# A change to a kernel

A Trainium2 kernel in raw Bass. Each change is traced through the code before it is run; then its result is given, and at the end why.

## The inputs

The reference program's inputs, by name, type and shape:

~~~text
x: float32 [6250, 128]
src: int32 [106250]
dst: int32 [106250]
edge_attr_64: float32 [106250, 64]
edge_type_16: int32 [106250]
edge_weight: float32 [106250]
L0_gnn_k_w: float32 [4, 32, 32]
L0_gnn_q_w: float32 [4, 32, 32]
L0_gnn_v_w: float32 [4, 32, 32]
L0_gnn_wk1_w: float32 [32, 64]
L0_gnn_wk1_b: float32 [32]
L0_gnn_wk2_w: float32 [32, 32]
L0_gnn_wk2_b: float32 [32]
L0_gnn_wkl_w: float32 [32, 32]
L0_gnn_wkl_b: float32 [32]
L0_gnn_wv1_w: float32 [32, 64]
L0_gnn_wv1_b: float32 [32]
L0_gnn_wv2_w: float32 [32, 32]
L0_gnn_wv2_b: float32 [32]
L0_gnn_wvl_w: float32 [32, 32]
L0_gnn_wvl_b: float32 [32]
L0_gnn_out_w: float32 [128, 128]
L0_gnn_out_b: float32 [128]
L0_gnn_ln1_g: float32 [128]
L0_gnn_ln1_b: float32 [128]
L0_gnn_ln2_g: float32 [128]
L0_gnn_ln2_b: float32 [128]
L1_gnn_Wp: float32 [128, 128]
L1_gnn_bp: float32 [128]
L1_gnn_W0: float32 [128, 128]
L1_gnn_b0: float32 [128]
L1_gnn_W1: float32 [128, 128]
L1_gnn_b1: float32 [128]
L1_gnn_W2: float32 [128, 128]
L1_gnn_b2: float32 [128]
L2_gnn_W1: float32 [128, 128]
L2_gnn_b1: float32 [128]
L2_gnn_W2: float32 [128, 128]
L2_gnn_b2: float32 [128]
L3_gnn_weight: float32 [8, 128, 128]
L3_gnn_alpha: float32 [16, 8]
L3_gnn_bias: float32 [128]
L3_gnn_w_self: float32 [128, 128]
L3_gnn_ln_gamma: float32 [128]
L3_gnn_ln_beta: float32 [128]
~~~

## The kernel

This version passes the check below. Parts that the changes do not touch are left out, as marked.

~~~python
from contextlib import ExitStack
import numpy as np
import concourse.bass as bass
from concourse import mybir
F32 = mybir.dt.float32
I32 = mybir.dt.int32
BF16 = mybir.dt.bfloat16
U32 = mybir.dt.uint32
ALU = mybir.AluOpType
ACT = mybir.ActivationFunctionType
AX = mybir.AxisListType.X
P = 128
LN_EPS = 1e-5
BIG = 1.0e38
HALF = 4
SLOTS = 2 * HALF
# ... lines 17 to 32 left out
    def at(self, v):
        return self.base + v
    def past(self, v):
        self.base += v
def build(nc, I, out):
    N, D = I["x"].shape
# ... lines 39 to 42 left out
    NB = N // PU
# ... lines 44 to 47 left out
    T = E - (P - 1) * STRIDE
# ... lines 49 to 51 left out
    TS = -(-(T + NB) // P) * P
    ITS = TS // SLOTS
    TI = TS + HALF
    NR = P * TS
# ... lines 56 to 60 left out
    def sb(ctx, name, shape, dt=F32):
        names[0] += 1
        return ctx.enter_context(nc.sbuf_tensor(f"{name}_{names[0]}", shape, dt))
    def ps(ctx, name, shape, dt=F32):
        names[0] += 1
        return ctx.enter_context(nc.psum_tensor(f"{name}_{names[0]}", shape, dt))
# ... lines 67 to 70 left out
    def linker(eng, s):
        def link(ins):
            s.past(1)
            ins.then_inc(s.h, 1)
            eng.wait_ge(s.h, s.base)
        return link
# ... lines 77 to 80 left out
    u_d = dram("u_d", (P, TS * D))
# ... lines 82 to 84 left out
    with top:
        ring = {name: sem(name) for name in RING_SEMS}
        s_v = sem("dve_chain")
        s_a = sem("act_chain")
        s_p = sem("pool_chain")
# ... lines 90 to 98 left out
        ioh = sb(top, "ioh", [P, P])
        ident = sb(top, "ident", [P, P])
        ones = sb(top, "ones", [P, P])
# ... lines 102 to 104 left out
        X = sb(top, "X", [P, NB, D])
        gdst_i = sb(top, "gdst_i", [P, TI], I32)
        realS = sb(top, "realS", [P, TS])
        keyT = sb(top, "keyT", [P, TS // P, P])
# ... lines 109 to 111 left out
        wD, wS = sb(top, "wD", [P, TS]), sb(top, "wS", [P, TS])
        locD, locS = sb(top, "locD", [P, TS]), sb(top, "locS", [P, TS])
        firstD, firstS = sb(top, "firstD", [1, TS], I32), sb(top, "firstS", [1, TS], I32)
# ... lines 115 to 119 left out
        def bc_mid(ap2, n):
            return ap2.unsqueeze(1).to_broadcast([ap2.shape[0], n, ap2.shape[1]])
        def bc_last(ap2, n):
            return ap2.unsqueeze(2).to_broadcast([ap2.shape[0], ap2.shape[1], n])
        def over(ap1, width):
            return bass.AP(ap1.tensor, 0, [[STRIDE * width, P], [1, T * width]])
        raw = ExitStack()
        srcf, dstf = sb(raw, "srcf", [P, TI]), sb(raw, "dstf", [P, TI])
        wf, relf = sb(raw, "wf", [P, TI]), sb(raw, "relf", [P, TI])
        real = sb(raw, "real", [P, TI])
        with ExitStack() as c:
# ... lines 131 to 139 left out
            def _(sp):
                for r in ring.values():
                    sp.sem_inc(r.h, AHEAD)
# ... lines 143 to 146 left out
                sp.dma_start(wf[:, 0:T], over(I["edge_weight"], 1)).then_inc(s_ld.h, 16)
# ... lines 148 to 151 left out
            def _(pool):
                link = linker(pool, s_p)
                link(nc.gpsimd.memset(ident[:, :], 0.0))
                link(nc.gpsimd.affine_select(out=ident[:, :], in_=ident[:, :], compare_op=ALU.not_equal, fill=1.0,
# ... lines 156 to 158 left out
                link(nc.gpsimd.iota(ioh[:, :], [[1, P]], base=0, channel_multiplier=0,
# ... lines 160 to 163 left out
            def _(dve):
                link = linker(dve, s_v)
                dve.memset(ones[:, :], 1.0)
                dve.memset(epsc[:, :], LN_EPS)
                dve.memset(halfc[:, :], 0.5)
                dve.memset(wf[:, T:TI], 0.0)
                dve.memset(X[:, :, :], 0.0).then_inc(s_x1.h, 1)
                dve.wait_ge(s_ld.h, 80)
                dve.wait_ge(s_p.h, 5)
                link(dve.tensor_scalar(own[:, :], own[:, :], float(N), None, ALU.min))
                link(dve.tensor_scalar(last[:, :], trash[:, :], float(N + P - 1), None, ALU.is_equal))
                link(dve.tensor_scalar(nlast[:, :], last[:, :], -float(N), float(N), ALU.mult, ALU.add))
                for raw_i, keyf in ((isrc, srcf), (idst, dstf)):
                    link(dve.tensor_copy(keyf[:, 0:T], raw_i[:, :]))
                    link(dve.tensor_scalar(keyf[:, STRIDE:T], keyf[:, STRIDE:T], last[:, 0:1], nlast[:, 0:1],
                                           ALU.mult, ALU.add))
                    link(dve.memset(keyf[:, T:TI], float(N)))
                    link(dve.tensor_copy(keyf[:, T:T + NB], own[:, :]))
                link(dve.tensor_scalar(wf[:, STRIDE:T], wf[:, STRIDE:T], last[:, 0:1], None, ALU.mult))
# ... lines 183 to 187 left out
                link(dve.scalar_tensor_tensor(relf[:, :], dstf[:, :], float(NT), relf[:, :], ALU.mult, ALU.add))
            s_ld.past(80)
            s_x1.past(1)
        s_diag = ring["diag_ready"]
        s_bc = ring["keys_broadcast"]
        s_oh = ring["onehots_ready"]
        s_ohT = ring["onehots_transposed"]
        s_ohc = ring["transposes_kept"]
        s_upd = ring["counts_updated"]
        s_cur = ring["counts_kept"]
        s_look = ring["lookups_ready"]
        s_bef = ring["ranks_ready"]
        s_pos = ring["positions_ready"]
# ... lines 201 to 205 left out
        def carry():
            nc.gpsimd.sem_inc(s_went.h, 1)
        def set_bounds(pool, *tables):
            bound.clear()
            for t in tables:
                if t.shape[0] not in bound:
                    bound[t.shape[0]] = pool.to_reg(t.shape[0] - 1)
        def gather(dst, table, idx, s):
            nc.gpsimd.indirect_dma_start(dst, None, table, bass.IndirectOffsetOnAxis(ap=idx.bitcast(U32), axis=0),
                                         bounds_check=bound[table.shape[0]], oob_is_err=True).then_inc(s.h, 16)
        def scatter(table, idx, src, s, add=True):
            nc.gpsimd.indirect_dma_start(table, bass.IndirectOffsetOnAxis(ap=idx.bitcast(U32), axis=0), src, None,
                                         bounds_check=bound[table.shape[0]], oob_is_err=True,
                                         **({"compute_op": ALU.add} if add else {})).then_inc(s.h, 16)
        def digits(dve, link, keyf, hi, lo, tf, ti):
            link(dve.tensor_scalar(tf[:, :], keyf[:, :], 1.0 / NB, None, ALU.mult))
            link(dve.tensor_copy(ti[:, :], tf[:, :]))
            link(dve.tensor_copy(hi[:, :], ti[:, :]))
            link(dve.scalar_tensor_tensor(lo[:, :], hi[:, :], -float(NB), keyf[:, :], ALU.mult, ALU.add))
            link(dve.tensor_scalar(tf[:, :], lo[:, :], 0.0, None, ALU.is_lt))
            link(dve.tensor_tensor(hi[:, :], hi[:, :], tf[:, :], ALU.subtract))
            link(dve.scalar_tensor_tensor(lo[:, :], tf[:, :], float(NB), lo[:, :], ALU.mult, ALU.add))
            link(dve.tensor_scalar(tf[:, :], lo[:, :], float(NB), None, ALU.is_ge))
            link(dve.tensor_tensor(hi[:, :], hi[:, :], tf[:, :], ALU.add))
# ... lines 230 to 245 stand in the diff
                slot = sb(c, "slot", [P, 2, HALF, rec.shape[1]])
                cur = sb(c, "cur", [P, 2, NB])
                pre, pre2 = sb(c, "pre", [P, NB]), sb(c, "pre2", [P, NB])
                tot, posf = sb(c, "tot", [P, 1]), sb(c, "posf", [P, HALF])
# ... lines 250 to 263 stand in the diff
                    @block.vector
# ... lines 265 to 270 stand in the diff
                        with dve.Fori(0, ITS) as i:
# ... lines 272 to 286 stand in the diff
                            link(dve.tensor_copy(wsum[:, :], pcur[:, 0:NB]))
                        dve.tensor_reduce(tot[:, :], cnt[:, :], AX, ALU.add).then_inc(s_x1.h, 1)
                        link(dve.tensor_copy(pre[:, :], cnt[:, :]))
                        a, b, step = pre, pre2, 1
                        while step < NB:
                            link(dve.tensor_copy(b[:, 0:step], a[:, 0:step]))
                            link(dve.tensor_tensor(b[:, step:NB], a[:, step:NB], a[:, 0:NB - step], ALU.add))
                            a, b, step = b, a, 2 * step
                        link(dve.tensor_tensor(a[:, :], a[:, :], cnt[:, :], ALU.subtract))
                        dve.wait_ge(s_t.h, s_t.at(2))
                        link(dve.tensor_copy(tot[:, :], pbase[:, 0:1]))
                        link(dve.tensor_scalar(cur[:, 1, :], a[:, :], tot[:, 0:1], None, ALU.add))
                    @block.tensor
                    def _(pe):
                        pe.wait_ge(s_x4.h, s_x4.at(1))
                        for q in (pcnt, pcur):
                            nc.tensor.matmul(q[:, 0:NB], zero[:, :], zero[:, 0:NB], start=True, stop=False,
                                             skip_group_check=True)
                        with pe.Fori(0, ITS) as i:
                            for h in range(2):
                                pe.wait_ge(s_oh.h, s_oh.at(i * 2 + h + 1))
                                for u in range(HALF):
                                    ins = nc.tensor.matmul(pcnt[:, 0:NB], ohh[:, h, u, :], ohl[:, h, u, :],
                                                           start=False, stop=False, skip_group_check=True)
                                    if wsum is not None:
                                        ins = nc.tensor.matmul(pcur[:, 0:NB], ohh[:, h, u, :], ohw[:, h, u, :],
                                                               start=False, stop=False, skip_group_check=True)
                                ins.then_inc(s_upd.h, 1)
                        nc.tensor.matmul(pcur[:, 0:NB], zero[:, :], zero[:, 0:NB], start=False, stop=True,
                                         skip_group_check=True)
                        nc.tensor.matmul(pcnt[:, 0:NB], zero[:, :], zero[:, 0:NB], start=False, stop=True,
                                         skip_group_check=True).then_inc(s_t.h, 1)
                        pe.wait_ge(s_x1.h, s_x1.at(1))
                        pe.wait_ge(s_p.h, s_p.base)
                        nc.tensor.matmul(pbase[:, 0:1], triu[:, :], tot[:, :], start=True,
                                         stop=True).then_inc(s_t.h, 1)
                    s_x1.past(1)
                    s_x4.past(1)
# ... lines 325 to 366 stand in the diff
                                    dve.wait_ge(s.h, s.at(16 * i))
                                dve.tensor_copy(pos_i[:, h, :], posf[:, :]).then_inc(s_pos.h, 1)
# ... lines 369 to 416 stand in the diff
                            return
                        for a, b in ((0, T // SLOTS), (T // SLOTS, ITS)):
                            with sp.Fori(a, b) as i:
                                for h in range(2):
                                    for u in range(HALF):
                                        s = scattered[h * HALF + u]
                                        sp.wait_ge(s.h, s.at(16 * i))
                                    sp.dma_start(slot[:, h, :, 4:RW],
                                                 attributes[:, bass.ds((i * SLOTS + h * HALF - a * SLOTS) * EC,
                                                                       HALF * EC)]
                                                 .rearrange("p (u d) -> p u d", d=EC)).then_inc(attr_landed[h].h, 16)
                    @block.gpsimd
                    def _(pool):
                        set_bounds(pool, rec)
                        with pool.Fori(0, ITS) as i:
                            for h in range(2):
                                c0 = i * SLOTS + h * HALF
                                pool.wait_ge(s_pos.h, s_pos.at(i * 2 + h + 1))
                                pool.tensor_copy(slot[:, h, :, 0:4], recs[:, bass.ds(c0, HALF), :]).then_inc(s_p.h, 1)
                                pool.wait_ge(s_p.h, s_p.at(i * 2 + h + 1))
                                if attributes is not None:
                                    pool.wait_ge(attr_landed[h].h, attr_landed[h].at(i * 16 + 16))
                                carry()
                                for u in range(HALF):
                                    scatter(rec, pos_i[:, h, u:u + 1], slot[:, h, u, :], scattered[h * HALF + u],
# ... lines 442 to 451 stand in the diff
                        for h in range(2):
                            attr_landed[h].past(16 * ITS)
        attr_landed = [sem(f"attr{h}_landed") for h in range(2)]
        s_cmp = ring["previous_positions_ready"]
        sort_stage(srcf, (relf, wf, srcf, real), rec_s, scount, degs, over(I["edge_attr_64"], EC))
        sort_stage(dstf, (srcf, wf, dstf, real), rec_d, degd, None)
        raw.close()
        def sorted_lists(rec, gidx, weight, local, first, flag=None, keyrows=None):
            NBK, w = TS // P, rec.shape[1]
            outs = [gidx, weight, None] + ([flag] if flag is not None else [])
            nf = len(outs)
            with ExitStack() as c:
                rows = sb(c, "rows", [P, 2, P, w])
                key = sb(c, "key", [P, TS])
                pt = ps(c, "pt", [P, 2, 512])
                pk = ps(c, "pk", [P, 2, 512])
                block = c.enter_context(nc.Block())
                outs[2] = key
                @block.sync
                def _(sp):
                    for k in range(NBK):
                        if k >= 2:
                            sp.wait_ge(s_x1.h, s_x1.at(k - 1))
                        sp.dma_start(rows[:, k % 2, :, :].rearrange("t p f -> t (p f)"),
# ... lines 476 to 478 left out
                def _(pe):
                    for k in range(NBK):
# ... lines 481 to 483 left out
                        for f in range(nf):
                            ins = nc.tensor.transpose(pt[:, k % 2, f * P:(f + 1) * P], rows[:, k % 2, :, f],
                                                      ident[:, :])
                        ins.then_inc(s_t.h, 1)
                        pe.wait_ge(s_x1.h, s_x1.at(k + 1))
                        nc.tensor.matmul(pk[:, k % 2, 0:P], ones[0:1, :], key[0:1, k * P:(k + 1) * P], start=True,
                                         stop=True).then_inc(s_x2.h, 1)
                @block.vector
                def _(dve):
                    link = linker(dve, s_v)
                    link(dve.memset(gidx[:, :], 0))
                    for k in range(NBK):
                        cols = slice(k * P, (k + 1) * P)
                        dve.wait_ge(s_t.h, s_t.at(k + 1))
                        if keyrows is not None:
                            dve.tensor_copy(keyrows[:, k, :], rows[:, k % 2, :, 2])
                        for f, o in enumerate(outs):
                            ins = dve.tensor_copy(o[:, cols], pt[:, k % 2, f * P:(f + 1) * P])
                        ins.then_inc(s_x1.h, 1)
                        dve.wait_ge(s_x1.h, s_x1.at(k + 1))
                        dve.tensor_copy(first[:, cols], key[0:1, cols])
                        dve.wait_ge(s_x2.h, s_x2.at(k + 1))
                        link(dve.tensor_tensor(local[:, cols], key[:, cols], pk[:, k % 2, 0:P], ALU.subtract))
                    if flag is not None:
# ... lines 508 to 519 left out
        V = sb(top, "V", [P, NB, D])
        def ln_dve(dve, link, act_req, act_done, src, dst):
            link(dve.tensor_reduce(red[:, :], src[:, :, :], AX, ALU.add))
            link(dve.tensor_scalar(red[:, :], red[:, :], 1.0 / D, None, ALU.mult))
            link(dve.tensor_tensor(src[:, :, :], src[:, :, :], bc_last(red[:, :], D), ALU.subtract))
            link(dve.tensor_tensor(dst[:, :, :], src[:, :, :], src[:, :, :], ALU.mult))
            link(dve.tensor_reduce(red[:, :], dst[:, :, :], AX, ALU.add))
            dve.tensor_scalar(red[:, :], red[:, :], 1.0 / D, LN_EPS, ALU.mult, ALU.add).then_inc(act_req.h, 1)
# ... lines 528 to 531 left out
            link(dve.tensor_tensor(dst[:, :, :], src[:, :, :], bc_last(red[:, :], D), ALU.mult))
# ... lines 533 to 538 left out
        def dve_stage(body, rows=(), n_ln=0, act_extra=None):
            with ExitStack() as c:
# ... lines 541 to 550 left out
                def _(dve):
                    link = linker(dve, s_v)
# ... lines 553 to 561 left out
        def node_mm(src, weights):
            steps = NB // GB
            with ExitStack() as c:
# ... lines 565 to 568 left out
                pT = ps(c, "pT", [P, 2, 4, P])
                pO = ps(c, "pO", [P, GB, 512])
# ... lines 571 to 574 left out
                def _(dve):
                    with dve.Fori(0, steps) as i:
                        dve.wait_ge(s_tr.h, s_tr.at(i))
                        dve.tensor_copy(xb[:, :, :], src[:, bass.ds(i * GB, GB), :]).then_inc(s_blk.h, 1)
                @block.tensor
                def _(pe):
                    with pe.Fori(0, steps) as i:
                        pe.wait_ge(s_blk.h, s_blk.at(i + 1))
                        pe.wait_ge(s_trc.h, s_trc.at(i))
                        for g in range(GB):
                            ins = nc.tensor.transpose(pT[:, g // 4, g % 4, :], xb[:, g, :], ident[:, :])
# ... lines 586 to 594 left out
                def _(act):
                    with act.Fori(0, steps) as i:
                        act.wait_ge(s_tr.h, s_tr.at(i + 1))
                        act.wait_ge(s_mm.h, s_mm.at(i * nw))
                        nc.scalar.activation(xT[:, 0:4, :], pT[:, 0, :, :], ACT.Copy)
                        nc.scalar.activation(xT[:, 4:5, :], pT[:, 1, 0:1, :], ACT.Copy).then_inc(s_trc.h, 1)
                        for k, (rhs, dst, func, dr) in enumerate(weights):
# ... lines 602 to 608 left out
                            else:
                                nc.scalar.activation(dst[:, bass.ds(i * GB, GB), :], pO[:, :, 0:w],
                                                     func).then_inc(s_ev.h, 1)
                @block.sync
                def _(sp):
                    if not any(is_dram):
                        return
                    with sp.Fori(0, steps) as i:
                        for k, (rhs, dst, func, dr) in enumerate(weights):
                            if dr:
                                w = rhs.shape[1]
                                sp.wait_ge(s_ev.h, s_ev.at(i * nw + k + 1))
                                sp.dma_start(dst[:, bass.ds(i * GB, GB), :], stage[:, :, 0:w]).then_inc(s_st.h, 16)
# ... lines 622 to 642 left out
        def window_sum(table, gidx, weight, local, first, dst):
            with ExitStack() as c:
# ... lines 645 to 648 left out
                pw = ps(c, "pw", [P, 2, HALF, P])
                with nc.Block() as block:
                    @block.scalar
                    def _(act):
                        with act.Fori(0, ITS) as i:
                            for h in range(2):
                                for u in range(HALF):
                                    act.wait_ge(g_landed[h * HALF + u].h, g_landed[h * HALF + u].at(i * 16))
                                nc.scalar.activation(gi[:, h, :], gidx[:, bass.ds(i * SLOTS + h * HALF, HALF)],
                                                     ACT.Copy).then_inc(s_ix[h].h, 1)
# ... lines 659 to 680 left out
                    def _(dve):
                        link = linker(dve, s_v)
                        link(dve.memset(resT[:, :], 0.0))
                        def onehots(c0, h):
                            for u in range(HALF):
                                col = bass.ds(c0 + u, 1)
                                if weight is None:
                                    ins = dve.tensor_scalar(oh[:, h, u, :], ioh[:, :], local[:, col], None,
                                                            ALU.is_equal)
                                else:
                                    ins = dve.tensor_scalar(oh[:, h, u, :], ioh[:, :], local[:, col],
                                                            weight[:, col], ALU.is_equal, ALU.mult)
                            ins.then_inc(s_eq.h, 1)
                        with dve.Fori(0, ITS) as i:
                            for h in range(2):
                                dve.wait_ge(s_cmb.h, s_cmb.at(i * 2 + h - 1))
                                onehots(i * SLOTS + h * HALF, h)
                            for h in range(2):
                                n = i * 2 + h
                                _, keys = nc.values_load_multi_w_load_instructions(
                                    first[0:1, bass.ds(i * SLOTS + h * HALF, HALF)], engines=(mybir.EngineType.DVE,),
                                    min_val=0, max_val=N)
                                dve.wait_ge(s_cmb.h, s_cmb.at(n + 1))
                                for u, k in enumerate(keys):
                                    dve.wait_ge(s_stg.h, s_stg.at(n * HALF + u))
                                    at_k = resT[:, bass.ds(k, P)]
# ... lines 707 to 715 left out
        def turn_back(c, resT, dst):
# ... lines 717 to 719 left out
            pT = ps(c, "pT", [P, 2, 4, P])
            with nc.Block() as block:
                @block.vector
                def _(dve):
                    with dve.Fori(0, steps) as i:
                        dve.wait_ge(s_tr.h, s_tr.at(i))
                        dve.tensor_copy(xb[:, :, :],
                                        resT[:, :].rearrange("f (p b) -> f b p", b=NB)[:, bass.ds(i * GB, GB), :])\
                            .then_inc(s_blk.h, 1)
                @block.tensor
                def _(pe):
                    with pe.Fori(0, steps) as i:
                        pe.wait_ge(s_blk.h, s_blk.at(i + 1))
                        pe.wait_ge(s_trc.h, s_trc.at(i))
                        if R < P:
                            pe.sem_inc(s_went.h, 1)
                        for g in range(GB):
                            ins = nc.tensor.transpose(pT[:, g // 4, g % 4, 0:R], xb[:, g, :], ident[0:R, 0:R])
                        ins.then_inc(s_tr.h, 1)
                @block.scalar
                def _(act):
                    with act.Fori(0, steps) as i:
                        act.wait_ge(s_tr.h, s_tr.at(i + 1))
                        nc.scalar.activation(dst[:, bass.ds(i * GB, 4), :], pT[:, 0, :, 0:R], ACT.Copy)
                        nc.scalar.activation(dst[:, bass.ds(i * GB + 4, 1), :], pT[:, 1, 0:1, 0:R],
                                             ACT.Copy).then_inc(s_trc.h, 1)
# ... lines 746 to 758 left out
        with ExitStack() as c:
# ... lines 760 to 764 left out
            pw = ps(c, "pw", [P, 4, 512])
# ... lines 766 to 768 left out
            def _(dve):
                link = linker(dve, s_v)
# ... lines 771 to 776 left out
                for b in range(NBAS):
                    dst = rel if b == 0 else wtmp[:, :, :]
                    link(dve.tensor_tensor(dst, bc_mid(wbas[:, b, :], NT), bc_last(alf[:, :, b], D), ALU.mult))
# ... lines 780 to 821 left out
            def _(pe):
                pe.wait_ge(s_ld.h, s_ld.at(16 * n_w))
                nc.tensor.matmul(pw[:, 0, 0:QW], qn[:, :], ql[:, :], start=True, stop=True).then_inc(s_t.h, 1)
                for k in range(3):
                    nc.tensor.transpose(pw[:, 1 + k, 0:D], nat[k][:, :], ident[:, :]).then_inc(s_t.h, 1)
# ... lines 827 to 830 left out
        def affine(dve, link, t, k_mul, k_add):
            if k_mul is not None:
                link(dve.tensor_tensor(t[:, :, :], t[:, :, :], bc_mid(rowb[:, k_mul, :], NB), ALU.mult))
            link(dve.tensor_tensor(t[:, :, :], t[:, :, :], bc_mid(rowb[:, k_add, :], NB), ALU.add))
# ... lines 835 to 839 left out
        node_mm(Y, [(w_kv[:, :], nodes(kv_t), ACT.Copy, True), (w_q[:, :], nodes(q_t), ACT.Copy, True)])
# ... lines 841 to 852 left out
        qkA, ringU, ringR = carve(Y, (TS, NH), (2, HALF, D), (2, HALF, D))
# ... lines 854 to 865 left out
        with ExitStack() as c:
            gk = sb(c, "gk", [P, 2, HALF], I32)
            KV, Qw, at = carve(Z, (2, HALF, 2 * D), (2, HALF, QW), (2, HALF, EC))
            U, t1, t2, ohT = carve(V, (2, HALF, D), (HALF, D), (HALF, D), (2, HALF, P))
            ohb = sb(c, "ohb", [P, 2, HALF, P], BF16)
            identb = sb(c, "identb", [P, P], BF16)
            aT = sb(c, "aT", [2 * EC, 2, HALF // 2 * P])
            sa, se, sl, sr, hid = [sb(c, n, [4 * KH, HALF // 2 * P]) for n in ("sa", "se", "sl", "sr", "hid")]
            pA, pH = ps(c, "pA", [2 * EC, 4, P]), ps(c, "pH", [4 * KH, 512])
            pW = ps(c, "pW", [P, 8, 2 * KH])
            pOT = ps(c, "pOT", [P, 8, P], BF16)
            pQ = ps(c, "pQ", [P, HALF, 256])
            block = c.enter_context(nc.Block())
            @block.sync
            def _(sp):
                with sp.Fori(0, ITS) as i:
                    for h in range(2):
                        c0 = i * SLOTS + h * HALF
                        sp.wait_ge(s_aT.h, s_aT.at(i * 2 + h - 1))
                        sp.dma_start(at[:, h, :, :],
                                     rec_s.rearrange("(t p) f -> p t f", p=P)[:, bass.ds(c0, HALF), 4:RW])\
                            .then_inc(attr_landed[h].h, 16)
                        _, keys = nc.values_load_multi_w_load_instructions(
                            firstS[0:1, bass.ds(c0, HALF)], engines=(mybir.EngineType.SP,), min_val=0, max_val=N)
                        sp.wait_ge(s_lookq.h, s_lookq.at(i * 2 + h - 1))
                        for u, k in enumerate(keys):
                            sp.dma_start(Qw[:, h, u, :], q_t[bass.ds(k, P), :]).then_inc(g2_landed[h * HALF + u].h, 16)
                    for h in range(2):
                        sp.wait_ge(s_u.h, s_u.at(i * 2 + h + 1))
                        sp.dma_start(u_d[:, bass.ds((i * SLOTS + h * HALF) * D, HALF * D)],
# ... lines 896 to 909 left out
            def _(act):
                act.preload_act_table_set("natural_log_exp_and_others")
                with act.Fori(0, ITS) as i:
                    for h in range(2):
                        for u in range(HALF):
                            act.wait_ge(g_landed[h * HALF + u].h, g_landed[h * HALF + u].at(16 * i))
                        nc.scalar.activation(gk[:, h, :], gdst_i[:, bass.ds(i * SLOTS + h * HALF, HALF)],
                                             ACT.Copy).then_inc(s_ix[h].h, 1)
                        n = i * 2 + h
                        act.wait_ge(s_ohT.h, s_ohT.at(n + 1))
                        act.wait_ge(s_lookq.h, s_lookq.at(n - 1))
                        nc.scalar.activation(ohT[:, h, :, :], pOT[:, 0:HALF, :], ACT.Copy).then_inc(s_ohc.h, 1)
                        act.wait_ge(s_aT.h, s_aT.at(n + 1))
                        act.wait_ge(s_hid.h, s_hid.at(n - 1))
                        nc.scalar.activation(aT[:, h, :], pA[:, 0:HALF // 2, :].rearrange("p u q -> p (u q)"),
                                             ACT.Copy).then_inc(s_aTc.h, 1)
# ... lines 926 to 936 left out
            def _(pe):
                with pe.Fori(0, ITS) as i:
                    for h in range(2):
                        n = i * 2 + h
                        pe.wait_ge(s_oh.h, s_oh.at(n + 1))
                        pe.wait_ge(s_ohc.h, s_ohc.at(n))
                        for u in range(HALF):
                            ins = nc.tensor.transpose(pOT[:, u, :], ohb[:, h, u, :], identb[:, :])
                        ins.then_inc(s_ohT.h, 1)
                        pe.wait_ge(attr_landed[h].h, attr_landed[h].at(i * 16 + 16))
                        pe.wait_ge(s_aTc.h, s_aTc.at(n))
                        for g in range(HALF // 2):
                            ins = nc.tensor.transpose(pA[:, g, :],
                                                      at[:, h, 2 * g:2 * g + 2, :].rearrange("p u d -> p (u d)"),
                                                      ident[:, :])
# ... lines 952 to 956 left out
                        pe.wait_ge(s_ohc.h, s_ohc.at(n + 1))
                        pe.wait_ge(s_u.h, s_u.at(n))
                        for u in range(HALF):
                            pe.wait_ge(g2_landed[h * HALF + u].h, g2_landed[h * HALF + u].at(16 * i + 16))
                            ins = nc.tensor.matmul(pQ[:, u, 0:QW], ohT[:, h, u, :], Qw[:, h, u, :], start=True,
# ... lines 962 to 964 left out
                        for g in range(HALF // 2):
                            o = pW[:, 2 * g:2 * g + 2, :].rearrange("p u k -> p (u k)")
                            nc.tensor.matmul(o, hid[:, g * P:(g + 1) * P], w2[:, :], start=True, stop=False)
                            ins = nc.tensor.matmul(o, ones[0:1, :], b2[:, :], start=False, stop=True)
                        ins.then_inc(s_W.h, 1)
            @block.vector
            def _(dve):
                link0 = linker(dve, s_v)
                link0(dve.tensor_copy(identb[:, :], ident[:, :]))
                with dve.Fori(0, ITS) as i:
                    for h in range(2):
                        n = i * 2 + h
                        def link(ins, j):
                            ins.then_inc(s_v.h, 1)
                            dve.wait_ge(s_v.h, s_v.at(n * 4 + j))
                        dve.wait_ge(s_ohT.h, s_ohT.at(n - 1))
                        for u in range(HALF):
                            ins = dve.tensor_scalar(ohb[:, h, u, :], ioh[:, :],
                                                    locS[:, bass.ds(i * SLOTS + h * HALF + u, 1)], None, ALU.is_equal)
                        ins.then_inc(s_oh.h, 1)
# ... lines 985 to 994 left out
                        link(dve.tensor_tensor(t1[:, :, :], KV[:, h, :, 0:D], pQ[:, :, 0:D], ALU.mult), 1)
                        dve.wait_ge(s_W.h, s_W.at(n + 1))
                        for u in range(HALF):
                            ins = dve.tensor_tensor(t2[:, u, :].rearrange("p (h k) -> p h k", h=NH),
                                                    t1[:, u, :].rearrange("p (h k) -> p h k", h=NH),
                                                    bc_mid(pW[:, u, 0:KH], NH), ALU.mult)
                        link(ins, 2)
                        scores = qkA[:, bass.ds(i * SLOTS + h * HALF, HALF), :]
                        link(dve.tensor_reduce(scores, t2[:, :, :].rearrange("p u (h k) -> p u h k", h=NH), AX,
# ... lines 1004 to 1006 left out
                        for u in range(HALF):
                            ins = dve.tensor_tensor(U[:, h, u, :].rearrange("p (h k) -> p h k", h=NH),
                                                    KV[:, h, u, D:2 * D].rearrange("p (h k) -> p h k", h=NH),
                                                    bc_mid(pW[:, u, KH:2 * KH], NH), ALU.mult)
                        ins.then_inc(s_u.h, 1)
            for s in (s_aT, s_aTc, s_hid, s_lg, s_rel, s_hr, s_W, s_u, s_oh, s_ohT, s_ohc, s_lookq):
                s.past(2 * ITS)
            s_a.past(4 * ITS)
            s_v.past(8 * ITS)
# ... lines 1016 to 1022 left out
        NBK = TS // P
        with ExitStack() as c:
# ... lines 1025 to 1031 left out
            G = sb(c, "G", [NH, TS])
            KF, KL = sb(c, "KF", [NH, TS]), sb(c, "KL", [NH, TS])
            C = sb(c, "C", [NH, TS])
            g1, g2 = sb(c, "g1", [NH, TS]), sb(c, "g2", [NH, TS])
            CT = sb(c, "CT", [P, NBK, NH])
            pS = ps(c, "pS", [P, 2, HALF, P])
            pR = ps(c, "pR", [P, 2, 512])
            block = c.enter_context(nc.Block())
            def across(pe, src, n):
                pe.wait_ge(s_x1.h, s_x1.at(n))
                for k in range(NBK):
                    ins = nc.tensor.transpose(pR[0:NH, k // 4, (k % 4) * P:(k % 4 + 1) * P], src[:, k, :],
                                              ident[:, :])
                ins.then_inc(s_x2.h, 1)
            def back(pe, n):
                pe.wait_ge(s_x1.h, s_x1.at(n))
                for k in range(NBK):
                    ins = nc.tensor.transpose(pR[:, 0, k * NH:(k + 1) * NH], C[:, k * P:(k + 1) * P],
                                              ident[0:NH, 0:NH])
                ins.then_inc(s_x2.h, 1)
            @block.tensor
            def _(pe):
                pe.wait_ge(s_x3.h, s_x3.at(1))
                for k in range(NBK):
                    if k >= 2:
                        pe.wait_ge(s_x3.h, s_x3.at(k))
                    for h in range(NH):
                        ins = nc.tensor.transpose(pS[:, k % 2, h, :], qkA[:, k * P:(k + 1) * P, h], ident[:, :])
# ... lines 1060 to 1066 left out
                for k in range(NBK):
                    pe.wait_ge(s_x4.h, s_x4.at(max(1, k)))
                    for h in range(NH):
                        ins = nc.tensor.transpose(pS[:, k % 2, h, :], F[:, k, h, :], ident[:, :])
                    ins.then_inc(s_t.h, 1)
            @block.vector
            def _(dve):
                link = linker(dve, s_v)
                r4 = bc_last(realS[:, :], NH)
                t4 = tmp[:, :, :, :].rearrange("t k h p -> t (k h p)").rearrange("p (t h) -> p t h", h=NH)
                link(dve.tensor_tensor(qkA[:, :, :], qkA[:, :, :], r4, ALU.mult))
# ... lines 1078 to 1101 left out
                def signal():
                    dve.sem_inc(s_x1.h, 1)
# ... lines 1104 to 1110 left out
                for a, edge, key, left in ((F, P - 1, KL, True), (B, 0, KF, False)):
# ... lines 1112 to 1115 left out
                    while s < TS:
                        lo, hi = slice(0, TS - s), slice(s, TS)
# ... lines 1118 to 1155 left out
        with ExitStack() as c:
# ... lines 1157 to 1161 left out
            with nc.Block() as block:
# ... lines 1163 to 1171 left out
                def _(pool):
                    with pool.Fori(0, ITS) as i:
                        for h in range(2):
# ... lines 1175 to 1178 left out
                            nc.gpsimd.tensor_tensor(ringR[:, h, :, :].rearrange("p u (h k) -> p (u h) k", h=NH),
                                                    ringU[:, h, :, :].rearrange("p u (h k) -> p (u h) k", h=NH),
                                                    bc_last(ex[:, h, :, :].rearrange("p u h -> p (u h)"), KH),
                                                    ALU.mult).then_inc(s_row.h, 1)
                @block.scalar
                def _(act):
                    with act.Fori(0, ITS) as i:
                        for h in range(2):
                            c0 = i * SLOTS + h * HALF
# ... lines 1188 to 1363 left out
~~~

## The check

Each version is built for the chip and then run in the instruction-level simulator with its race detector on. The run must end, and the outputs must be finite and agree with the reference within bounds. A version can fail by a data race, a semaphore race, a deadlock, NaN or inf, wrong values, a read of memory that it has not written, or a refusal by the build. The simulator fills memory that was never written with NaN and refuses most reads of bytes that still belong to an earlier tile.

## Change 1, to the kernel above

~~~diff
--- before.py
+++ after.py
@@ -230,16 +230,19 @@
             link(dve.scalar_tensor_tensor(lo[:, :], tf[:, :], -float(NB), lo[:, :], ALU.mult, ALU.add))
         def sort_stage(keyf, fields, rec, cnt, wsum, attributes=None):
             with ExitStack() as c:
-                tri = sb(c, "tri", [P, P])
+                ahead = sb(c, "ahead", [P, HALF, P])
+                tri = ahead[:, HALF - 1, :]
                 triu = sb(c, "triu", [P, P])
                 hi, lo = sb(c, "hi", [P, TI]), sb(c, "lo", [P, TI])
                 ti, tf = sb(c, "ti", [P, TI], I32), sb(c, "tf", [P, TI])
-                before = sb(c, "before", [P, TS])
-                prev = sb(c, "prev", [P, TS])
+                before = sb(c, "before", [P, HALF])
+                prev = sb(c, "prev", [P, HALF])
                 recs = sb(c, "recs", [P, TS, 4])
                 diag = sb(c, "diag", [P, 2, HALF, P])
-                junk = sb(c, "junk", [P, 2, HALF, P])
-                junk2 = sb(c, "junk2", [P, 2, HALF, NB])
+                same = sb(c, "same", [P, HALF * (HALF + 1) // 2 * P])
+                looked = sb(c, "looked", [P, HALF, NB])
+                ohhb, ohlb = sb(c, "ohhb", [P, 2, HALF, P], BF16), sb(c, "ohlb", [P, 2, HALF, NB], BF16)
+                identb = sb(c, "identb", [P, P], BF16)
                 ohh = sb(c, "ohh", [P, 2, HALF, P])
                 ohl, ohw = sb(c, "ohl", [P, 2, HALF, NB]), sb(c, "ohw", [P, 2, HALF, NB])
                 ohT = sb(c, "ohT", [P, 2, HALF, P])
@@ -250,14 +253,20 @@
                 pos_i = sb(c, "pos_i", [P, 2, HALF], I32)
                 zero = sb(c, "zero", [P, P])
                 pcnt, pcur, pbase = ps(c, "pcnt", [P, 512]), ps(c, "pcur", [P, 512]), ps(c, "pbase", [P, 512])
-                pbc, poT, plk = ps(c, "pbc", [P, HALF, P]), ps(c, "poT", [P, HALF, P]), ps(c, "plk", [P, 2, 512])
+                pbc, poT = ps(c, "pbc", [P, 2, HALF, P]), ps(c, "poT", [P, 2 * HALF, P], BF16)
+                plk = ps(c, "plk", [P, 2, HALF, P])
+                def onehots(c0, high, low):
+                    nc.vector.tensor_tensor(high, bc_mid(ioh[:, :], HALF), bc_last(hi[:, bass.ds(c0, HALF)], P),
+                                            ALU.is_equal)
+                    return nc.vector.tensor_tensor(low, bc_mid(ioh[:, 0:NB], HALF),
+                                                   bc_last(lo[:, bass.ds(c0, HALF)], NB), ALU.is_equal)
                 with nc.Block() as block:
                     @block.gpsimd
                     def _(pool):
                         link = linker(pool, s_p)
-                        for m in (tri, triu):
-                            link(nc.gpsimd.memset(m[:, :], 1.0))
-                        link(nc.gpsimd.affine_select(out=tri[:, :], in_=tri[:, :], compare_op=ALU.is_gt, fill=0.0,
+                        link(nc.gpsimd.memset(ahead[:, :, :], 1.0))
+                        link(nc.gpsimd.memset(triu[:, :], 1.0))
+                        link(nc.gpsimd.affine_select(out=tri, in_=tri, compare_op=ALU.is_gt, fill=0.0,
                                                      base=0, pattern=[[-1, P]], channel_multiplier=1))
                         link(nc.gpsimd.affine_select(out=triu[:, :], in_=triu[:, :], compare_op=ALU.is_gt, fill=0.0,
                                                      base=0, pattern=[[1, P]], channel_multiplier=-1))
@@ -265,6 +274,7 @@
                     def _(dve):
                         link = linker(dve, s_v)
                         dve.memset(zero[:, :], 0.0).then_inc(s_x4.h, 1)
+                        dve.tensor_copy(identb[:, :], ident[:, :])
                         for k, f in enumerate(fields):
                             dve.tensor_copy(recs[:, :, k], f[:, 0:TS])
                         digits(dve, link, keyf, hi, lo, tf, ti)
@@ -272,15 +282,14 @@
                             for h in range(2):
                                 c0 = i * SLOTS + h * HALF
                                 dve.wait_ge(s_upd.h, s_upd.at(i * 2 + h - 1))
-                                for u in range(HALF):
-                                    col = bass.ds(c0 + u, 1)
-                                    dve.tensor_scalar(ohh[:, h, u, :], ioh[:, :], hi[:, col], None, ALU.is_equal)
-                                    ins = dve.tensor_scalar(ohl[:, h, u, :], ioh[:, 0:NB], lo[:, col], None,
-                                                            ALU.is_equal)
-                                    if wsum is not None:
-                                        ins = dve.tensor_scalar(ohw[:, h, u, :], ioh[:, 0:NB], lo[:, col],
-                                                                wf[:, col], ALU.is_equal, ALU.mult)
-                                ins.then_inc(s_oh.h, 1)
+                                onehots(c0, ohh[:, h, :, :], ohl[:, h, :, :]).then_inc(s_cmp.h, 1)
+                                if wsum is not None:
+                                    dve.wait_ge(s_cmp.h, s_cmp.at(i * 2 + h + 1))
+                                    dve.tensor_tensor(ohw[:, h, :, :], ohl[:, h, :, :],
+                                                      bc_last(wf[:, bass.ds(c0, HALF)], NB),
+                                                      ALU.mult).then_inc(s_oh.h, 1)
+                                else:
+                                    dve.sem_inc(s_oh.h, 1)
                         dve.wait_ge(s_t.h, s_t.at(1))
                         link(dve.tensor_copy(cnt[:, :], pcnt[:, 0:NB]))
                         if wsum is not None:
@@ -325,42 +334,38 @@
                     s_t.past(2)
                     s_oh.past(2 * ITS)
                     s_upd.past(2 * ITS)
+                    s_cmp.past(2 * ITS)
                 with nc.Block() as block:
                     @block.vector
                     def _(dve):
-                        link = linker(dve, s_v)
+                        def keys_of(n, h, c0):
+                            dve.wait_ge(s_bc.h, s_bc.at(n - 1))
+                            dve.tensor_tensor(diag[:, h, :, :], bc_mid(ident[:, :], HALF),
+                                              bc_last(keyf[:, bass.ds(c0, HALF)], P), ALU.mult).then_inc(s_diag.h, 1)
+                            dve.wait_ge(s_upd.h, s_upd.at(n - 1))
+                            dve.wait_ge(s_bef.h, s_bef.at(n - 1))
+                            onehots(c0, ohhb[:, h, :, :], ohlb[:, h, :, :]).then_inc(s_oh.h, 1)
+                        keys_of(0, 0, 0)
                         with dve.Fori(0, ITS) as i:
                             for h in range(2):
                                 n = i * 2 + h
                                 c0 = i * SLOTS + h * HALF
-                                dve.wait_ge(s_bc.h, s_bc.at(i * 2 + h - 1))
-                                dve.tensor_tensor(diag[:, h, :, :], bc_mid(ident[:, :], HALF),
-                                                  bc_last(keyf[:, bass.ds(c0, HALF)], P),
-                                                  ALU.mult).then_inc(s_diag.h, 1)
-                                dve.wait_ge(s_upd.h, s_upd.at((i * 2 + h - 1) * HALF))
-                                dve.wait_ge(s_bef.h, s_bef.at(i * 2 + h - 1))
-                                for u in range(HALF):
-                                    col = bass.ds(c0 + u, 1)
-                                    dve.tensor_scalar(ohh[:, h, u, :], ioh[:, :], hi[:, col], None, ALU.is_equal)
-                                    ins = dve.tensor_scalar(ohl[:, h, u, :], ioh[:, 0:NB], lo[:, col], None,
-                                                            ALU.is_equal)
-                                ins.then_inc(s_oh.h, 1)
+                                keys_of(n + 1, 1 - h, c0 + HALF)
                                 dve.wait_ge(s_bc.h, s_bc.at(n + 1))
                                 for u in range(HALF):
-                                    col = bass.ds(c0 + u, 1)
-                                    dve.scalar_tensor_tensor(junk[:, h, u, :], pbc[:, u, :], keyf[:, col], tri[:, :],
-                                                             ALU.is_equal, ALU.mult, accum_out=before[:, col])
-                                for u in range(HALF):
-                                    col = bass.ds(c0 + u, 1)
-                                    dve.wait_ge(s_look.h, s_look.at(n * HALF + u + 1))
-                                    ins = dve.scalar_tensor_tensor(junk2[:, h, u, :], plk[:, u % 2, 0:NB], 1.0,
-                                                                   ohl[:, h, u, :], ALU.mult, ALU.mult,
-                                                                   accum_out=prev[:, col])
-                                    ins.then_inc(s_cmp.h, 1)
-                                dve.wait_ge(s_cmp.h, s_cmp.at(n * HALF + HALF))
-                                cols = bass.ds(c0, HALF)
-                                dve.tensor_tensor(posf[:, :], before[:, cols], prev[:, cols],
-                                                  ALU.add).then_inc(s_bef.h, 1)
+                                    a, w = u * (u + 1) // 2 * P, (u + 1) * P
+                                    dve.scalar_tensor_tensor(
+                                        same[:, a:a + w], pbc[:, h, :, :].rearrange("p u q -> p (u q)")[:, 0:w],
+                                        keyf[:, bass.ds(c0 + u, 1)],
+                                        ahead[:, :, :].rearrange("p u q -> p (u q)")[:, HALF * P - w:HALF * P],
+                                        ALU.is_equal, ALU.mult, accum_out=before[:, u:u + 1])
+                                dve.wait_ge(s_look.h, s_look.at(n + 1))
+                                dve.tensor_tensor(looked[:, :, :], plk[:, h, :, 0:NB], ohlb[:, h, :, :],
+                                                  ALU.mult).then_inc(s_cmp.h, 1)
+                                dve.wait_ge(s_cmp.h, s_cmp.at(n * 2 + 1))
+                                dve.tensor_reduce(prev[:, :], looked[:, :, :], AX, ALU.add).then_inc(s_cmp.h, 1)
+                                dve.wait_ge(s_cmp.h, s_cmp.at(n * 2 + 2))
+                                dve.tensor_tensor(posf[:, :], before[:, :], prev[:, :], ALU.add).then_inc(s_bef.h, 1)
                                 dve.wait_ge(s_bef.h, s_bef.at(n + 1))
                                 for u in range(HALF):
                                     s = scattered[h * HALF + u]
@@ -369,48 +374,50 @@
                                 dve.wait_ge(s_pos.h, s_pos.at(n + 1))
                     @block.tensor
                     def _(pe):
+                        def keys_of(n, h):
+                            pe.wait_ge(s_diag.h, s_diag.at(n + 1))
+                            pe.wait_ge(s_bef.h, s_bef.at(n - 1))
+                            nc.tensor.matmul(pbc[:, h, :, :].rearrange("p u q -> p (u q)"), ones[:, :],
+                                             diag[:, h, :, :].rearrange("p u q -> p (u q)"), start=True,
+                                             stop=True).then_inc(s_bc.h, 1)
+                            pe.wait_ge(s_oh.h, s_oh.at(n + 1))
+                            pe.wait_ge(s_ohc.h, s_ohc.at(n))
+                            for u in range(HALF):
+                                ins = nc.tensor.transpose(poT[:, u, :], ohhb[:, h, u, :], identb[:, :])
+                            ins.then_inc(s_ohT.h, 1)
                         nc.tensor.matmul(pcur[:, 0:NB], ident[:, :], cur[:, 1, :], start=True, stop=False,
                                          skip_group_check=True)
+                        keys_of(0, 0)
                         with pe.Fori(0, ITS) as i:
                             for h in range(2):
                                 n = i * 2 + h
-                                pe.wait_ge(s_diag.h, s_diag.at(n + 1))
-                                pe.wait_ge(s_bef.h, s_bef.at(n))
-                                nc.tensor.matmul(pbc[:, :, :].rearrange("p u q -> p (u q)"), ones[:, :],
-                                                 diag[:, h, :, :].rearrange("p u q -> p (u q)"), start=True,
-                                                 stop=True).then_inc(s_bc.h, 1)
-                                pe.wait_ge(s_oh.h, s_oh.at(n + 1))
-                                pe.wait_ge(s_ohc.h, s_ohc.at(n))
+                                keys_of(n + 1, 1 - h)
+                                pe.wait_ge(s_ohc.h, s_ohc.at(n + 1))
+                                pe.wait_ge(s_cur.h, s_cur.at(n))
+                                pe.wait_ge(s_bef.h, s_bef.at(n - 1))
                                 for u in range(HALF):
-                                    ins = nc.tensor.transpose(poT[:, u, :], ohh[:, h, u, :], ident[:, :])
-                                ins.then_inc(s_ohT.h, 1)
-                                pe.wait_ge(s_ohc.h, s_ohc.at(n + 1))
+                                    ins = nc.tensor.matmul(plk[:, h, u, 0:NB], ohT[:, h, u, :], cur[:, 1 - h, :],
+                                                           start=True, stop=True)
+                                ins.then_inc(s_look.h, 1)
                                 for u in range(HALF):
-                                    t = n * HALF + u
-                                    pe.wait_ge(s_cur.h, s_cur.at(t))
-                                    nc.tensor.matmul(pcur[:, 0:NB], ohh[:, h, u, :], ohl[:, h, u, :], start=False,
-                                                     stop=False, skip_group_check=True).then_inc(s_upd.h, 1)
-                                    if u >= 2:
-                                        pe.wait_ge(s_cmp.h, s_cmp.at(t - 1))
-                                    else:
-                                        pe.wait_ge(s_bef.h, s_bef.at(n))
-                                    nc.tensor.matmul(plk[:, u % 2, 0:NB], ohT[:, h, u, :], cur[:, (u + 1) % 2, :],
-                                                     start=True, stop=True).then_inc(s_look.h, 1)
+                                    ins = nc.tensor.matmul(pcur[:, 0:NB], ohhb[:, h, u, :], ohlb[:, h, u, :],
+                                                           start=False, stop=False, skip_group_check=True)
+                                ins.then_inc(s_upd.h, 1)
                     @block.scalar
                     def _(act):
+                        def transposes_of(n, h):
+                            act.wait_ge(s_ohT.h, s_ohT.at(n + 1))
+                            act.wait_ge(s_look.h, s_look.at(n - 1))
+                            nc.scalar.activation(ohT[:, h, :, :], poT[:, 0:HALF, :], ACT.Copy).then_inc(s_ohc.h, 1)
                         act.preload_act_table(ACT.Exp)
+                        transposes_of(0, 0)
                         with act.Fori(0, ITS) as i:
                             for h in range(2):
                                 n = i * 2 + h
-                                act.wait_ge(s_ohT.h, s_ohT.at(n + 1))
-                                act.wait_ge(s_look.h, s_look.at((i * 2 + h - 1) * HALF))
-                                nc.scalar.activation(ohT[:, h, :, :], poT[:, :, :], ACT.Copy).then_inc(s_ohc.h, 1)
-                                for u in range(HALF):
-                                    t = n * HALF + u
-                                    act.wait_ge(s_upd.h, s_upd.at(t + 1))
-                                    act.wait_ge(s_look.h, s_look.at(t))
-                                    nc.scalar.activation(cur[:, u % 2, :], pcur[:, 0:NB],
-                                                         ACT.Copy).then_inc(s_cur.h, 1)
+                                transposes_of(n + 1, 1 - h)
+                                act.wait_ge(s_upd.h, s_upd.at(n + 1))
+                                act.wait_ge(s_look.h, s_look.at(n))
+                                nc.scalar.activation(cur[:, h, :], pcur[:, 0:NB], ACT.Copy).then_inc(s_cur.h, 1)
                     @block.sync
                     def _(sp):
                         if attributes is None:
@@ -442,10 +449,11 @@
                                             add=False)
                         for s in range(SLOTS):
                             pool.wait_ge(scattered[s].h, scattered[s].at(16 * ITS))
-                    for s in (s_diag, s_bc, s_oh, s_ohT, s_ohc, s_bef, s_pos, s_p):
+                    for s in (s_diag, s_bc, s_oh, s_ohT, s_ohc):
+                        s.past(2 * ITS + 1)
+                    for s in (s_bef, s_pos, s_p, s_upd, s_cur, s_look):
                         s.past(2 * ITS)
-                    for s in (s_upd, s_cur, s_look, s_cmp):
-                        s.past(2 * ITS * HALF)
+                    s_cmp.past(4 * ITS)
                     for s in range(SLOTS):
                         scattered[s].past(16 * ITS)
                     if attributes is not None:
~~~

### Trace

1. The diff, hunk by hunk.
- Setup: `ahead` [P,4,P] holds `tri` in its last slot. `before` and `prev` shrink to [P,HALF]; `same`, `looked`, `ohhb`, `ohlb` and `identb` are new.
- PSUM: `pbc` gains a half index, `poT` becomes bf16 with 8 slots, and `plk` becomes [P,2,HALF,P]. A helper `onehots` is added, and Pool fills `ahead`.
- Counting block: `identb` is copied. One-hots become two `tensor_tensor`, signalled on `s_cmp`; `s_oh` comes from the `ohw` multiply or from `dve.sem_inc`. `s_cmp.past(2 * ITS)` is added.
- Ranking block, DVE: `keys_of` runs one half ahead, with wide compares and lookups over a whole half.
- Ranking block, PE and ACT: `keys_of` and `transposes_of` run ahead, with one lookup group, one update and one `cur` copy per half.
- End: the `past` totals change.

2. PSUM space and operands. `pcnt`, `pcur` and `pbase` take three banks. `pbc` is 2·4·128·4 = 4096 B, two banks; `poT` is 8·128·2 = 2048 B, one; `plk` is 4096 B, two. The total is eight of eight. One `pbc` matmul writes 512 fp32 columns, which is one bank. The transposes go from bf16 to bf16, and 0/1 values are exact. DVE writes no PSUM, and each compare has one PSUM tensor input. SBUF loses `junk`, `junk2` and most of `before` and `prev`, so there is no net growth.

3. Who fills the new buffers? `memset(ahead)` is linked before `affine_select(out=tri, ...)`. `identb` comes from `ident` in the counting block, and PE reads it in the next block. `keys_of(0, 0, 0)` fills half 0, and trip n fills half n+1. On the last trip, n = 2·ITS-1 and c0+HALF = TS, so columns TS..TS+3 are read. `keyf`, `hi` and `lo` have TI = TS+4 columns, and `digits` covers `[:, :]`. In bounds and written.

4. Does the wide rank count the right elements? For u=0, w=128 and the mask is `tri`. For u=3, w=512 and the mask is three slots of ones followed by `tri`, against `pbc` columns 0..3. That counts all equal keys in earlier columns and the strictly earlier partitions of the present one. The `same` offsets 0, 128, 384, 768 end at 1280 = 10·128, its size. The lookup for n=0 reads `cur[:, 1, :]`, the initial base; ACT writes `cur[:, h, :]` after the update, and n=1 reads `cur[:, 0, :]`. The values are right.

5. Can the run-ahead stall? Trip n=0: DVE `keys_of(1)` waits for `s_upd` at 0, PE `keys_of(1)` for `s_ohc` at 1, given by `transposes_of(0, 0)`. PE then does lookup 0 and update 0. ACT `transposes_of(1)` needs `s_ohT` at 2 and `s_look` at 0; its `cur` copy needs `s_upd` at 1 and `s_look` at 0. Middle n=5: DVE `keys_of(6)` needs `s_upd` at 5, the update of half 4 in PE's preceding trip. PE lookup 5 needs `s_cur` at 5, from ACT trip 4. On the last trip, the extra half makes 2·ITS+1 increments of `s_diag`, `s_bc`, `s_oh`, `s_ohT` and `s_ohc`, matching the `past` lines; `s_cmp` gains two per half, 4·ITS. No cycle.

6. Are the ranking block's reuses ordered? `pbc` half 1-h is rewritten after `s_bef.at(n)`, so DVE has finished half n-1. `plk` half h is rewritten after `s_bef.at(n-1)`, so half n-2 is read; half n-1 lies in the other bank. `ohT` half 1-h is rewritten after `s_look.at(n)`. `ohhb` half 1-h waits for `s_upd.at(n)`. PE writes `pcur` for n+1 only after `s_cur.at(n+1)`. `poT` waits for `s_ohc`. `looked` is reduced after `s_cmp.at(n*2+1)`, and `prev` is added after `s_cmp.at(n*2+2)`. Each closes by its named wait.

7. Does `s_oh` in the counting block still mean that the one-hots are written? The removed code had `ins.then_inc(s_oh.h, 1)` on the last one-hot instruction. With `wsum`, DVE executes `dve.wait_ge(s_cmp.h, s_cmp.at(i * 2 + h + 1))`, then the `ohw` multiply carries `.then_inc(s_oh.h, 1)`. That wait also covers the read of `ohl` by the multiply, so the first call is ordered.

8. The other branch is `dve.sem_inc(s_oh.h, 1)` with no wait for `s_cmp` in front of it. Is it reached? `sort_stage(dstf, (srcf, wf, dstf, real), rec_d, degd, None)` puts `None` in `wsum`, so every half of the second call takes it. For i=0, h=0: two `tensor_tensor` write `ohh[:, 0]` (512 columns) and `ohl[:, 0]`, with only `s_cmp` attached to completion. The following instruction increments `s_oh` to base+1.

9. Does that increment follow completion? The Trainium skill's PSUM page says semaphore operations are sequencer instructions, that the sequencer waits only for dispatch of earlier engine instructions, and that a trailing increment is no completion signal. PE then passes `pe.wait_ge(s_oh.h, s_oh.at(i * 2 + h + 1))` and issues the `pcnt` matmuls on `ohh[:, h, u, :]` and `ohl[:, h, u, :]`. Could another wait help? PE waits for nothing on `s_cmp` in this block; `s_x4` covers only `zero`. DVE's `s_upd.at(i * 2 + h - 1)` at the next half only protects an older half. At half 2 the reading can likewise meet the rewrite of slot 0. By contrast, the printed Pool code waits for `s_p` before `carry()`, its own bare increment.

10. Could this be a semaphore race instead? `s_oh` has a single incrementer in program order, and its total of 2·ITS agrees with `past`. What is unordered is the DVE write to `ohh` and `ohl` against the PE read.

11. Weighing. The first sort call looks ordered, and space, bounds and stalls close. The second call reads the counting one-hots with nothing ordering their write, on every half, so the race detector should report it before any wrong count matters. What remains uncertain is whether the bare increment is modelled as following the engine's completion. The forecast is a data race on the one-hots of the second sort.

Verdict before the run: it fails with a data race (chance of passing: 15 in 100).

### Result

The version read memory that it had not written, or went out of bounds.

~~~text
RuntimeError: Attempt to read data for sbuf tensor ohl_87 (id: 86) accessed memory that's potentially conflicting with
  - ohl_54 (line 63, 
~~~

## Trying a fix

Steps 8 and 9 found it. `ohl_87` is the `ohl` of the second sort, whose `wsum` is `None`; `ohl_54` is likely that of the first. PE read bytes not yet rewritten. The message is cut after line 63, the allocation in `sb`. `s_oh` must ride on the write itself.

~~~diff
--- before.py
+++ after.py
@@ -283,6 +283,7 @@
                                 c0 = i * SLOTS + h * HALF
                                 dve.wait_ge(s_upd.h, s_upd.at(i * 2 + h - 1))
-                                onehots(c0, ohh[:, h, :, :], ohl[:, h, :, :]).then_inc(s_cmp.h, 1)
+                                made = onehots(c0, ohh[:, h, :, :], ohl[:, h, :, :])
                                 if wsum is not None:
+                                    made.then_inc(s_cmp.h, 1)
                                     dve.wait_ge(s_cmp.h, s_cmp.at(i * 2 + h + 1))
                                     dve.tensor_tensor(ohw[:, h, :, :], ohl[:, h, :, :],
@@ -290,5 +291,5 @@
                                                       ALU.mult).then_inc(s_oh.h, 1)
                                 else:
-                                    dve.sem_inc(s_oh.h, 1)
+                                    made.then_inc(s_oh.h, 1)
                         dve.wait_ge(s_t.h, s_t.at(1))
                         link(dve.tensor_copy(cnt[:, :], pcnt[:, 0:NB]))
@@ -335,5 +336,6 @@
                     s_oh.past(2 * ITS)
                     s_upd.past(2 * ITS)
-                    s_cmp.past(2 * ITS)
+                    if wsum is not None:
+                        s_cmp.past(2 * ITS)
                 with nc.Block() as block:
                     @block.vector
~~~

In the second sort `s_oh` now follows completion of the `ohl` write, with the `ohh` write earlier on the same queue, as in the removed code. `s_oh` still totals 2·ITS. `s_cmp` gains nothing in that counting block, so its `past` is skipped there and the ranking block starts at the right base. The first sort is unchanged. The remaining risk is an ordering or value fault later in the run that this early stop hid. Chance of passing: 85 in 100.

The patched version passed the check.

The run confirms that `s_oh`, attached to the last compare, removes the early read in the second sort, and that nothing behind it fails the check; the patched version was not run on a chip. The patch cures the fault and gives up nothing of the change: no wait is added. The hunk that makes `s_cmp.past(2 * ITS)` conditional was not tested alone. The printed lines show no other place that has to be mended.

## Why change 1 failed

The deciding rule is the Trainium skill's, on its PSUM page: a sequencer's semaphore increment waits for dispatch of earlier engine instructions, not for their completion. A chip could therefore count from stale one-hots (not run). Before the change these lines were protected by `ins.then_inc(s_oh.h, 1)` on the last one-hot instruction, with the earlier ones covered by VectorE's strict FIFO.

The trace in hindsight. Steps 7 to 9 reached the real cause. Step 11 went wrong in the class: it forecast "a data race on the one-hots of the second sort" and did not ask which checker meets the early read first.

Steps 8 and 9 already had the order: PE can read at i=0, h=0, before the second call's first write of `ohl`. The `ohl` allocation sits inside `with ExitStack() as c:` in `sort_stage`, and the function is called twice, so the second `ohl` may reuse freed memory. The check says that most reads of bytes still belonging to an earlier tile are refused. Together these pointed to a refused read on the first trip; step 3 asked the first-write question only for the new buffers, not for the counting `ohl` of the second call.

The bank total of step 2, the `same` end of 1280 in step 4 and the `2·ITS+1` totals of step 5 hold.

To carry over. When a completion increment on a compute instruction becomes a bare `sem_inc`, check on every branch for a wait that covers that instruction's completion, or an explicit drain of its engine, between the instruction and the bare increment. If the buffer is allocated anew per call, the early first read may be refused as another tile's bytes instead of being reported as a race.
